# Node phases rebalanced: row-scaling and gamma multiplies split between the Vector and GpSimd engines, with longer stage lags in the first normalisation pipeline

A Trainium2 kernel in raw Bass, reviewed for correctness before it was run.

## The reference

~~~python
import numpy as np
import jax
import jax.numpy as jnp
def _softmax(x, axis=-1):
    return jax.nn.softmax(x, axis=axis)
def _gelu(x):
    return jax.nn.gelu(x, approximate=True)
def _silu(x):
    return jax.nn.silu(x)
def _sigmoid(x):
    return jax.nn.sigmoid(x)
def _layernorm(x, axis=-1, eps=1e-05):
    m = jnp.mean(x, axis=axis, keepdims=True)
    v = jnp.var(x, axis=axis, keepdims=True)
    return (x - m) / jnp.sqrt(v + eps)
def _scatter_add(tgt, idx, src, axis=0):
    return tgt.at[idx].add(src)
def _segment_sum(src, seg, n):
    return jax.ops.segment_sum(src, seg, n)
kernel_name = 'mk_gnn_resnorm_d2_gnn_r32_b55eda'
def setup_inputs(seed: int=0):
    np.random.seed(seed)
    _w = jnp.asarray
    def _rec_inputs():
        import jax
        import jax.numpy as jnp
        _gk = jax.random.key(seed)
        x = -0.0004942 + 1 * jax.random.normal(jax.random.fold_in(_gk, 1), (30000, 128), jnp.float32)
        src = jax.random.randint(jax.random.fold_in(_gk, 2), (30000,), 0, 30000, jnp.int32)
        dst = jnp.minimum((30000 * jax.random.uniform(jax.random.fold_in(_gk, 3), (30000,)) ** 2.0).astype(jnp.int32), 29999)
        _o = jnp.argsort(dst, stable=True)
        src = src[_o]
        dst = dst[_o]
        node_vec1 = jax.random.uniform(jax.random.fold_in(_gk, 13), (30000, 1), jnp.float32, 0.0, 0.999994)
        return (x, src, dst, node_vec1)
    x, src, dst, node_vec1 = _rec_inputs()
    def _L0_gnn_setup():
        import jax, jax.numpy as jnp
        import numpy as np
        N = 30000
        E = 15000
        D_IN = 128
        D_OUT = 128
        EPS = 1e-05
        key = jax.random.key(seed)
        ks = jax.random.split(key, 5)
        h = jax.random.normal(ks[0], (N, D_IN), jnp.float32)
        snorm_n = jax.random.uniform(ks[1], (N, 1), jnp.float32)
        W_fc = jax.random.normal(ks[2], (D_OUT, D_IN), jnp.float32) / np.sqrt(D_IN)
        gamma = jnp.ones((D_OUT,), jnp.float32)
        beta = jnp.zeros((D_OUT,), jnp.float32)
        src = jax.random.randint(ks[3], (E,), 0, N, dtype=jnp.int32)
        dst = jax.random.randint(ks[4], (E,), 0, N, dtype=jnp.int32)
        return {'h': h, 'snorm_n': snorm_n, 'W_fc': W_fc, 'gamma': gamma, 'beta': beta, 'src': src, 'dst': dst}
    _L0_gnn_all = _L0_gnn_setup()
    _L0_gnn_in = {k: v for k, v in _L0_gnn_all.items() if k in ('W_fc', 'gamma', 'beta')}
    del _L0_gnn_all
    def _L1_gnn_setup():
        import jax, jax.numpy as jnp
        import numpy as np
        N_NODES = 50000
        N_EDGES = 25000
        H = 128
        LN_EPS = 1e-05
        key = jax.random.key(seed)
        ks = jax.random.split(key, 8)
        x = jax.random.normal(ks[0], (N_NODES, H), dtype=jnp.float32)
        edge_index = jax.random.randint(ks[1], (2, N_EDGES), 0, N_NODES, dtype=jnp.int64)
        W1 = jax.random.normal(ks[2], (2 * H, H), dtype=jnp.float32) * 0.02
        b1 = jnp.zeros((H,), dtype=jnp.float32)
        W2 = jax.random.normal(ks[3], (H, 1), dtype=jnp.float32) * 0.02
        b2 = jnp.zeros((1,), dtype=jnp.float32)
        gamma = jnp.ones((H,), dtype=jnp.float32)
        beta = jnp.zeros((H,), dtype=jnp.float32)
        return {'x': x, 'edge_index': edge_index, 'W1': W1, 'b1': b1, 'W2': W2, 'b2': b2, 'gamma': gamma, 'beta': beta}
    _L1_gnn_all = _L1_gnn_setup()
    _L1_gnn_in = {k: v for k, v in _L1_gnn_all.items() if k in ('W1', 'b1', 'W2', 'b2', 'gamma', 'beta')}
    del _L1_gnn_all
    return {'x': x, 'src': src, 'dst': dst, 'node_vec1': node_vec1, 'L0_gnn_W_fc': _L0_gnn_in['W_fc'], 'L0_gnn_gamma': _L0_gnn_in['gamma'], 'L0_gnn_beta': _L0_gnn_in['beta'], 'L1_gnn_W1': _L1_gnn_in['W1'], 'L1_gnn_b1': _L1_gnn_in['b1'], 'L1_gnn_W2': _L1_gnn_in['W2'], 'L1_gnn_b2': _L1_gnn_in['b2'], 'L1_gnn_gamma': _L1_gnn_in['gamma'], 'L1_gnn_beta': _L1_gnn_in['beta']}
def reference(x, src, dst, node_vec1, L0_gnn_W_fc, L0_gnn_gamma, L0_gnn_beta, L1_gnn_W1, L1_gnn_b1, L1_gnn_W2, L1_gnn_b2, L1_gnn_gamma, L1_gnn_beta):
    import jax
    import jax.numpy as jnp
    def _L0_gnn_ref(h, snorm_n, W_fc, gamma, beta, src, dst):
        import jax, jax.numpy as jnp
        import numpy as np
        N = 30000
        E = 15000
        D_IN = 128
        D_OUT = 128
        EPS = 1e-05
        z = h @ W_fc.T
        z_src = z[src]
        e = z_src * z[dst]
        m = jax.ops.segment_max(e, dst, num_segments=N)
        ex = jnp.exp(e - m[dst])
        denom = jax.ops.segment_sum(ex, dst, num_segments=N)
        alpha = ex / denom[dst]
        hout = jax.ops.segment_sum(alpha * z_src, dst, num_segments=N)
        hout = hout * snorm_n
        mu = jnp.mean(hout, axis=0)
        var = jnp.var(hout, axis=0)
        hout = (hout - mu) * jax.lax.rsqrt(var + EPS) * gamma + beta
        return jax.nn.elu(hout)
    def _L1_gnn_ref(x, edge_index, W1, b1, W2, b2, gamma, beta):
        import jax, jax.numpy as jnp
        import numpy as np
        N_NODES = 50000
        N_EDGES = 25000
        H = 128
        LN_EPS = 1e-05
        src = edge_index[0]
        tgt = edge_index[1]
        edge_feat = jnp.concatenate([x[src], x[tgt]], axis=1)
        h = jax.nn.relu(edge_feat @ W1 + b1)
        w = jax.nn.sigmoid(h @ W2 + b2)[:, 0]
        agg = jax.ops.segment_sum(w[:, None] * x[src], tgt, num_segments=x.shape[0])
        attended = x + agg
        mu = jnp.mean(attended, axis=-1, keepdims=True)
        var = jnp.mean(jnp.square(attended - mu), axis=-1, keepdims=True)
        out = (attended - mu) * jax.lax.rsqrt(var + LN_EPS) * gamma + beta
        return out
    edge_index = jnp.stack([src, dst])
    x = _layernorm(x + _L0_gnn_ref(x, node_vec1, L0_gnn_W_fc, L0_gnn_gamma, L0_gnn_beta, src, dst), axis=-1)
    x = _layernorm(x + _L1_gnn_ref(x, edge_index, L1_gnn_W1, L1_gnn_b1, L1_gnn_W2, L1_gnn_b2, L1_gnn_gamma, L1_gnn_beta), axis=-1)
    return x
_drawn_inputs = setup_inputs
def setup_inputs(seed=0):
    import zlib
    import numpy as np
    out = dict(_drawn_inputs(seed))
    spreads = {'L0_gnn_gamma': (1.0, 0.2),
     'L0_gnn_beta': (0.0, 0.1),
     'L1_gnn_b1': (0.0, 0.8),
     'L1_gnn_gamma': (1.0, 0.2),
     'L1_gnn_beta': (0.0, 0.1)}
    factors = {'L1_gnn_W1': 8.0, 'L1_gnn_W2': 8.0}
    for name, (base, spread) in spreads.items():
        noise = np.random.default_rng([zlib.crc32(name.encode()), seed]).standard_normal(out[name].shape)
        drawn = base * np.exp(spread * noise) if base else spread * noise
        out[name] = jnp.asarray(drawn.astype(out[name].dtype))
    for name, factor in factors.items():
        out[name] = (out[name] * factor).astype(out[name].dtype)
    return out
~~~

## The kernel before

This version passed the check below.

Parts that the change does not touch are left out, as marked.

~~~python
from contextlib import ExitStack
import concourse.bass as bass
from concourse import mybir
F32 = mybir.dt.float32
BF16 = mybir.dt.bfloat16
I32 = mybir.dt.int32
FP16 = mybir.dt.float16
ALU = mybir.AluOpType
ACT = mybir.ActivationFunctionType
P = 128
EPS = 1e-5
N_CONSTS = 12
BN_STEPS = 6
X_PARTS = 5
X_FROM = 3
ZERO_FIRST = 25
ZERO_STEP = 5
BANK_PAIR = [0, 2, 4, 6, 2]
ACT_NORM_FROM = 3
LN_EXP_TABLES = 6
BIG = 1.6e38
PEELED = 3
ROWS = 125
TPC = 4
CHUNK = ROWS * TPC
ESLOTS = 3
BEHIND = 2 * ESLOTS
NPART = 120
TPN = 5
WINDOW = 4
WARM = 7
NSLOTS = 5
STORE_LAG = 8
def later(k, n):
    return not isinstance(k, int) or k >= n
def pipeline(eng, count, slots, *stages):
    def step(k, u, i):
        for lag, fn in stages:
            if later(k, lag) and (not isinstance(k, int) or k - lag < count):
                fn(k - lag, (u - lag) % slots, i + (u - lag) // slots)
    for k in range(PEELED * slots):
        step(k, k % slots, k // slots)
    with eng.Fori(PEELED, count // slots) as i:
        for u in range(slots):
            step(i * slots + u, u, i)
    for k in range(count, count + max(lag for lag, _ in stages)):
        step(k, k % slots, k // slots)
def loads_done(i):
    return 16 * (i + 1)
def gnn_two_layers(nc, x, src, dst, snorm, w_fc, gamma0, beta0, w1, b1, w2, b2, gamma1, beta1, out):
    N, D = x.shape
    E = src.shape[0]
    assert N == E and D == P and E % (CHUNK * ESLOTS) == 0
    EC = E // CHUNK
    ET = E // ROWS
    PER_PART = N // NPART
    NCH = PER_PART // TPN
    EROWS = E // NPART
    HALVES = EROWS // ROWS
    assert PER_PART == HALVES * ROWS and WINDOW == TPC and TPC == ESLOTS + 1
    assert HALVES == 2 and NCH % NSLOTS == 0 and PER_PART * NPART == N
    keep_dram = nc.dram_tensor("keep_scratch", (E,), BF16, kind="Internal").ap()
    gate_dram = nc.dram_tensor("gate_scratch", (E,), BF16, kind="Internal").ap()
    hout_dram = nc.dram_tensor("hout_scratch", (N, D), F32, kind="Internal").ap()
    x1_dram = nc.dram_tensor("x1_scratch", (N, D), F32, kind="Internal").ap()
    agg_dram = nc.dram_tensor("agg_scratch", (N, D), F32, kind="Internal").ap()
    rel_dram = nc.dram_tensor("rel_scratch", (E,), FP16, kind="Internal").ap()
    first_dram = nc.dram_tensor("first_scratch", (ET,), I32, kind="Internal").ap()
    def node_chunk(table, c):
        return table[bass.ds(c * TPN * NPART, TPN * NPART), :].rearrange("(j p) f -> p j f", p=NPART)
    with ExitStack() as ctx:
        def sb(name, shape, dt=F32):
            return ctx.enter_context(nc.sbuf_tensor(name, shape, dt))
        def sem(name):
            return ctx.enter_context(nc.semaphore(name))
        def sems(name, n):
            return [sem(f"{name}{i}") for i in range(n)]
        psum = ctx.enter_context(nc.psum_tensor("psum", [P, 8 * 512], F32))
        banks = [psum[:, 512 * i:512 * (i + 1)] for i in range(8)]
        CW = TPN * D
# ... lines 81 to 87 left out
        ARENA = 18270
# ... lines 89 to 96 left out
        SRC, DST, END = range(3)
# ... lines 98 to 120 left out
        A = carve([EROWS] * 12)
# ... lines 122 to 128 left out
        ZER = max(TPN, TPC) * D
        HSLOTS = 3
        HALF_CHUNK = CHUNK // 2
        V = carve([TPC * D] * 9 + [CHUNK] * 11 + [CHUNK + 1] + [CHUNK // 2] * 2 * ESLOTS + [ZER] + [WINDOW * HALF_CHUNK] * HSLOTS + [WINDOW * D])
# ... lines 133 to 144 left out
        NV = carve([TPN * D] * (4 * NSLOTS) + [2 * NCH * 6] + [NSLOTS * TPN * 6] * 2 + [NSLOTS * TPN * 2] * 2 + [NSLOTS * TPN] * 4)
# ... lines 146 to 178 left out
        def by_width(eng, edge_pass):
            is_narrow = eng.value_load(flag[0:1, 0:1], min_val=0, max_val=1)
            with eng.If(is_narrow == 1):
                edge_pass(True)
            with eng.Else():
                edge_pass(False)
# ... lines 185 to 189 left out
                scattered=sems(f"scattered{n}_", ESLOTS), staged=sem(f"staged{n}"),
                turned=sem(f"turned{n}"), copied=sem(f"copied{n}"), product=sem(f"product{n}"),
                zs_copied=sem(f"zs_copied{n}"), weight=sem(f"weight{n}"), y_turned=sem(f"y_turned{n}"),
                y_rows=sem(f"y_rows{n}"), y_ready=sem(f"y_ready{n}"), logit=sem(f"logit{n}"),
                rel=sems(f"rel{n}_", ESLOTS), onehot=sem(f"onehot{n}"), window_copied=sem(f"window_copied{n}"), window_used=sem(f"window_used{n}"))
        L0, L1 = edge_sems(0), edge_sems(1)
        e_ready, carry_ready, gmax_ready, delta_ready = (sem(s) for s in ("e_ready", "carry_ready", "gmax_ready", "delta_ready"))
        act_step, exps_ready, w_ready, den_ready, num_ready = (sem(s) for s in ("act_step", "exps_ready", "w_ready", "den_ready", "num_ready"))
        rec_ready, ln_ready = sem("rec_ready"), sem("ln_ready")
        msg_ready = sem("msg_ready")
        hout_loaded = sems("hout_loaded", NSLOTS)
        kept = sem("kept")
        scaled, node_turned, stats0 = sem("scaled"), sem("node_turned"), sem("stats0")
        bn_step, bn_log, bn_root = sem("bn_step"), sem("bn_log"), sem("bn_root")
        x_loaded = sems("x_loaded", NSLOTS)
        neg_ready, exp_ready, elu_ready, elu_turned, s_ready = (
            sem(s) for s in ("neg_ready", "exp_ready", "elu_ready", "elu_turned", "s_ready"))
        norm_dve, norm_act = sem("norm_dve"), sem("norm_act")
        n1 = {s: sem("n1_" + s) for s in ("st", "mv", "log", "rs", "mb")}
        x1_stored = sem("x1_stored")
        agg_loaded = sems("agg_loaded", NSLOTS)
        out_stored = sems("out_stored", NSLOTS)
        n2 = {s: sem("n2_" + s) for s in ("att", "xb", "t", "s", "stA", "mvA", "logA", "rsA", "mbA", "normA", "stB", "mvB", "logB", "rsB", "mbB", "normB")}
        @block.sync
        def _(sp):
            col = lambda v: v.rearrange("(p o) -> p o", o=1)
            loads = [(src_i, src.rearrange("(p j) -> p j", p=NPART)),
                     (dst_i, dst.rearrange("(p j) -> p j", p=NPART)),
                     (w_fc_sb[:, :], w_fc), (w1_sb[:, :, :], w1.rearrange("(a k) h -> k a h", a=2)),
                     (w2_col[:, :], w2), (b1_col, col(b1)), (b2_col, b2.partition_broadcast(P)),
                     (g0_col, col(gamma0)), (be0_col, col(beta0)),
                     (g1_row[:, :], gamma1.partition_broadcast(NPART)),
                     (be1_row[:, :], beta1.partition_broadcast(NPART)),
                     (snorm_in[:, :, :], snorm.rearrange("(q h p) o -> q h (p o)", h=HALVES, p=NPART))]
            assert len(loads) == N_CONSTS
# ... lines 225 to 242 left out
            def gate_load(L, table, used, zero, narrow):
                def step(k, u, i):
                    if narrow:
                        if later(k, ESLOTS):
                            sp.wait_ge(L["onehot"], 2 * (k - ESLOTS + 1))
                            sp.nop(nofuse=True)
                        sp.dma_start(rel_t[u], rel_dram[bass.ds(k * CHUNK, CHUNK)].partition_broadcast(NPART)).then_inc(L["rel"][u], 16)
                    if later(k, ESLOTS):
                        sp.wait_ge(used, k - ESLOTS + 1)
                        sp.nop(nofuse=True)
                    sp.dma_start(gate_t[u][:, 0:CHUNK], table[bass.ds(k * CHUNK, CHUNK)].partition_broadcast(P)).then_inc(L["gates"][u], 16)
                    if narrow and zero is not None and isinstance(k, int) and X_FROM <= k < X_FROM + X_PARTS:
                        c, w = k - X_FROM, PER_PART // X_PARTS
                        sp.dma_start(node_table[0:NPART, c * w * D:(c + 1) * w * D].rearrange("p (t f) -> p t f", f=D),
                                     x[c * w * NPART:(c + 1) * w * NPART, :].rearrange("(t p) f -> p t f", p=NPART)).then_inc(x_resident, 16)
                    if zero is not None:
                        sp.dma_start(zero[bass.ds(k * CHUNK, CHUNK), :].rearrange("(p t) f -> p t f", t=TPN),
                                     zeros[0:CHUNK // TPN, 0:CW].rearrange("p (t f) -> p t f", f=D)).then_inc(agg_zeroed, 16)
                return step
            sp.wait_ge(flag_step, 2)
            by_width(sp, lambda narrow: pipeline(sp, EC, ESLOTS, (0, gate_load(L0, gate_dram, gmax_ready, agg_dram, narrow))))
            for u in range(ESLOTS):
                sp.wait_ge(L0["scattered"][u], 16 * TPC * (EC // ESLOTS))
            def hout_load(c, u, i):
                if later(c, NSLOTS):
                    sp.wait_ge(scaled, c - NSLOTS + 1)
                sp.dma_start(nx[u], node_chunk(hout_dram, c)).then_inc(hout_loaded[u], 16)
            pipeline(sp, NCH, NSLOTS, (0, hout_load))
            def x_load(c, u, i):
                if later(c, NSLOTS):
                    sp.wait_ge(s_ready, c - NSLOTS + 1)
                sp.dma_start(nx[u], node_chunk(x, c)).then_inc(x_loaded[u], 16)
            sp.wait_ge(scaled, NCH)
            def x1_store(c, u, i):
                sp.wait_ge(norm_dve, c + 1)
                sp.wait_ge(norm_act, c + 1)
                sp.dma_start(node_chunk(x1_dram, c), node_rows(c)).then_inc(x1_stored, 16)
            pipeline(sp, NCH, NSLOTS, (0, x_load), (STORE_LAG, x1_store))
            by_width(sp, lambda narrow: pipeline(sp, EC, ESLOTS, (0, gate_load(L1, keep_dram, L1["y_ready"], None, narrow))))
            for u in range(ESLOTS):
                sp.wait_ge(L1["scattered"][u], 16 * TPC * (EC // ESLOTS))
            def agg_load(c, u, i):
                if later(c, NSLOTS):
                    sp.wait_ge(n2["normA"], c - NSLOTS + 1)
                sp.dma_start(nx[u], node_chunk(agg_dram, c)).then_inc(agg_loaded[u], 16)
            def out_store(c, u, i):
                sp.wait_ge(n2["normB"], c + 1)
                sp.dma_start(node_chunk(out, c), no[u]).then_inc(out_stored[u], 16)
            pipeline(sp, NCH, NSLOTS, (0, agg_load), (STORE_LAG, out_store))
            for u in range(NSLOTS):
                sp.wait_ge(out_stored[u], 16 * (NCH // NSLOTS))
        @block.gpsimd
        def _(pool):
# ... lines 296 to 303 left out
            def gather(L, table, k, u, i, narrow):
                if later(k, ESLOTS):
                    pool.wait_ge(L["turned"], k - ESLOTS + 1)
                    pool.nop(nofuse=True)
                if later(k, BEHIND + ESLOTS):
                    pool.wait_ge(L["scattered"][u], (i - BEHIND // ESLOTS) * 16 * TPC)
                pool.tensor_copy(idx_now[0:ROWS, u, :, :],
                                 idx_all[0:ROWS, bass.ds(k, 1), :, :].rearrange("r o n t -> r (o n) t")).then_inc(L["staged"], 1)
                pool.wait_ge(L["staged"], k + 1)
                pool.nop(nofuse=True)
                ends = [(SRC, rows_s)] + [(DST, rows_d)] * gathers_dst(L, k, narrow)
                for t in range(TPC):
                    for n, rows in ends:
                        pool.indirect_dma_start(
                            out=rows[u][0:ROWS, t, :], out_offset=None, in_=table,
                            in_offset=bass.IndirectOffsetOnAxis(ap=idx_now[0:ROWS, u, n, t:t + 1], axis=0),
                        ).then_inc(L["gathered"][u], 16)
            def scatter(L, table, k, u):
                pool.wait_ge(L["y_rows"], k + 1)
                pool.nop(nofuse=True)
                for t in range(TPC):
                    pool.indirect_dma_start(
                        out=table, out_offset=bass.IndirectOffsetOnAxis(ap=idx_now[0:ROWS, u, END, t:t + 1], axis=0),
                        in_=rows_y[u][0:ROWS, t, :], in_offset=None, bounds_check=N - 1, oob_is_err=False,
                    ).then_inc(L["scattered"][u], 16)
# ... lines 329 to 338 left out
                        scatter(L, result, i * ESLOTS + u - BEHIND, u)
                for k in range(EC, EC + BEHIND):
                    u = k % ESLOTS
                    pool.wait_ge(L["scattered"][u], (k // ESLOTS - BEHIND // ESLOTS) * 16 * TPC)
                    pool.tensor_copy(idx_now[0:ROWS, u, END, :], idx_all[0:ROWS, k, END, :]).then_inc(L["staged"], 1)
                    pool.wait_ge(L["staged"], k + 1)
                    scatter(L, result, k - BEHIND, u)
            pool.wait_ge(idx_ready, 3)
            pool.wait_ge(gates_stored, 48)
            pool.wait_ge(max_turned, 2)
            pool.wait_ge(flag_step, 2)
            by_width(pool, lambda narrow: edge_pass(L0, x, hout_dram, hout_zeroed, NCH, narrow))
            def add_exp(c, u, i):
                pool.wait_ge(exp_ready, c + 1)
                pool.tensor_tensor(relu_c[u], relu_c[u], exp_c[u], ALU.add).then_inc(elu_ready, 1)
            pipeline(pool, NCH, NSLOTS, (0, add_exp))
            pool.wait_ge(x1_stored, 16 * NCH)
            by_width(pool, lambda narrow: edge_pass(L1, x1_dram, agg_dram, agg_zeroed, EC, narrow))
            def add_rows(c, u, i):
                pool.wait_ge(agg_loaded[u], loads_done(i))
                pool.nop(nofuse=True)
                pool.tensor_tensor(nx[u], nx[u], node_rows(c), ALU.add).then_inc(n2["att"], 1)
                if later(c, NSLOTS):
                    pool.wait_ge(n2["mvB"], c - NSLOTS + 1)
                    pool.nop(nofuse=True)
                pool.tensor_tensor(ne[u], node_rows(c), be1_row[:, :].unsqueeze(1).to_broadcast([NPART, TPN, D]), ALU.add).then_inc(n2["xb"], 1)
            def times_gamma(c, u, i):
                pool.wait_ge(n2["normA"], c + 1)
                pool.nop(nofuse=True)
                pool.tensor_tensor(nv[u], nv[u], g1_row[:, :].unsqueeze(1).to_broadcast([NPART, TPN, D]), ALU.mult).then_inc(n2["t"], 1)
            pipeline(pool, NCH, NSLOTS, (0, add_rows), (2, times_gamma))
        @block.tensor
        def _(pe):
            pe.wait_ge(ident_ready, 1)
            pe.wait_ge(consts, 16 * N_CONSTS)
            pe.wait_ge(tables, 3)
            for n, tab in enumerate((src_f, dst_f, end_f)):
                for h in range(HALVES):
                    mm = pe.transpose(banks[n][0:ROWS, h * NPART:(h + 1) * NPART],
                                      tab[:, h * ROWS:(h + 1) * ROWS], ident[0:NPART, 0:NPART])
                mm.then_inc(idx_turned, 1)
            pe.transpose(banks[3][:, 0:P], w_fc_sb[:, :], ident[:, :]).then_inc(idx_turned, 1)
# ... lines 381 to 385 left out
            def expand(L, narrow):
                def stage(k, u, i):
                    if not narrow:
                        return
                    if gathers_dst(L, k, narrow):
                        pe.nop(nofuse=True).then_inc(L["window_used"], TPC)
                        return
                    if later(k, ESLOTS):
# ... lines 394 to 428 left out
            def products0(k, u, i):
                pe.wait_ge(L0["copied"], k + 1)
                if later(k, 1):
                    pe.wait_ge(L0["zs_copied"], k)
                    pe.wait_ge(e_ready, k)
                pe.matmul(banks[2][:, 0:CHUNK], w_fcT[:, :], xsT, start=True, stop=True)
                pe.matmul(banks[3][:, 0:CHUNK], w_fcT[:, :], xdT, start=True, stop=True).then_inc(L0["product"], 1)
            pe.wait_ge(idx_ready, 4)
            pe.wait_ge(flag_step, 2)
            pe.wait_ge(first_ready, 16)
            by_width(pe, lambda narrow: pipeline(pe, EC, ESLOTS, (2, products0), (4, turn_back(L0, [y_t] * ESLOTS)),
                                                 (1, turn(L0, narrow)), (1, expand(L0, narrow))))
            def turn_nodes(c, u, i):
                pe.wait_ge(scaled, c + 1)
                if later(c, 2):
                    pe.wait_ge(kept, c - 1)
                pair = BANK_PAIR[u]
                for j in range(TPN):
                    mm = pe.transpose(banks[pair + j // 3][:, (j % 3) * NPART:(j % 3 + 1) * NPART],
                                      nv[u][:, j, :], ident[0:NPART, 0:NPART])
                mm.then_inc(node_turned, 1)
            pe.wait_ge(L0["y_rows"], EC)
            pipeline(pe, NCH, NSLOTS, (0, turn_nodes))
            def turn_elu(c, u, i):
                pe.wait_ge(elu_ready, c + 1)
                if later(c, 2):
                    pe.wait_ge(s_ready, c - 1)
                pair = BANK_PAIR[u]
                for j in range(TPN):
                    at = pair * 512 + j * D
                    mm = pe.transpose(psum[0:NPART, at:at + D], relu_c[u][:, j * NPART:(j + 1) * NPART], ident[:, :])
                mm.then_inc(elu_turned, 1)
            pipeline(pe, NCH, NSLOTS, (0, turn_elu))
            def hidden1(k, u, i):
                pe.wait_ge(L1["copied"], k + 1)
                if later(k, 1):
                    pe.wait_ge(L1["zs_copied"], k)
                pe.matmul(banks[2][:, 0:CHUNK], w1_sb[:, 0, :], xsT, start=True, stop=False)
                pe.matmul(banks[2][:, 0:CHUNK], w1_sb[:, 1, :], xdT, start=False, stop=True).then_inc(L1["product"], 1)
            def logit1(k, u, i):
                pe.wait_ge(L1["zs_copied"], k + 1)
                if later(k, 1):
                    pe.wait_ge(L1["weight"], k)
                pe.matmul(banks[3][:, 0:CHUNK], w2_wide[:, :], hid, start=True, stop=True).then_inc(L1["logit"], 1)
            pe.wait_ge(s_ready, NCH)
            by_width(pe, lambda narrow: pipeline(pe, EC, ESLOTS, (2, hidden1), (3, turn_back(L1, aggT)), (1, turn(L1, narrow)),
                                                 (2, logit1), (1, expand(L1, narrow))))
        @block.scalar
        def _(act):
# ... lines 478 to 487 left out
            def copy_windows(L, narrow):
                def stage(k, u, i):
                    if not narrow:
                        return
                    if gathers_dst(L, k, narrow):
                        act.nop(nofuse=True).then_inc(L["window_copied"], TPC)
                        return
                    if L is L0 and isinstance(k, int) and k == WARM:
# ... lines 496 to 500 left out
                    for t, first in enumerate(firsts):
                        if later(k, 1):
                            act.wait_ge(L["window_used"], (k - 1) * TPC + t + 1)
                            act.nop(nofuse=True)
                        act.copy(window[t], node_table[0:NPART, bass.ds(first * D, WINDOW * D)]).then_inc(L["window_copied"], 1)
                return stage
            def copy_in(L, free, narrow):
# ... lines 508 to 552 left out
            def keep_cols(c, u, i):
                act.wait_ge(node_turned, c + 1)
                pair = BANK_PAIR[u]
                act.copy(node_table[:, bass.ds(c * CW, 3 * NPART)], banks[pair][:, 0:3 * NPART])
                act.copy(node_table[:, bass.ds(c * CW + 3 * NPART, 2 * NPART)], banks[pair + 1][:, 0:2 * NPART]).then_inc(kept, 1)
            pipeline(act, NCH, NSLOTS, (0, keep_cols))
            act.wait_ge(bn_step, 1)
            act.activation(sd_col, mv0[:, 1:2], ACT.Ln, bias=eps_col).then_inc(bn_log, 1)
            act.wait_ge(bn_log, 1)
            act.activation(rs_col, sd_col, ACT.Exp, scale=-0.5).then_inc(bn_root, 1)
            act.wait_ge(bn_step, BN_STEPS)
            def elu(c, u, i):
                if later(c, NSLOTS):
                    act.wait_ge(elu_turned, c - NSLOTS + 1)
# ... lines 567 to 569 left out
                act.activation(exp_c[u], exp_c[u], ACT.Exp, scale=-1.0).then_inc(exp_ready, 1)
            def root(mv, rs, ready, log_done, done):
                def stage(c, u, i):
                    act.wait_ge(ready, c + 1)
                    act.activation(rs[:, u, :], mv[:, u, :, 1:2].rearrange("p j o -> p (j o)"), ACT.Ln, bias=eps_n[:, :]).then_inc(log_done, 1)
                    act.wait_ge(log_done, c + 1)
                    act.activation(rs[:, u, :], rs[:, u, :], ACT.Exp, scale=-0.5).then_inc(done, 1)
                return stage
            def norm_x1(c, u, i):
                act.wait_ge(n1["mb"], c + 1)
                for j in range(ACT_NORM_FROM, TPN):
                    row = node_row(c, j)
                    a = act.activation(row, row, ACT.Identity, bias=mbA[:, u, j:j + 1], scale=rsA[:, u, j:j + 1])
                a.then_inc(norm_act, 1)
            pipeline(act, NCH, NSLOTS, (0, elu), (1, root(mvA, rsA, n1["mv"], n1["log"], n1["rs"])), (2, norm_x1))
            def relu1(k, u, i):
                act.wait_ge(L1["product"], k + 1)
                if later(k, 1):
                    act.wait_ge(L1["logit"], k)
                act.activation(hid, banks[2][:, 0:CHUNK], ACT.Relu, bias=b1_col).then_inc(L1["zs_copied"], 1)
            def sigmoid1(k, u, i):
                act.wait_ge(L1["logit"], k + 1)
                if later(k, 1):
                    act.wait_ge(msg_ready, k)
                act.activation(att_w, banks[3][:, 0:CHUNK], ACT.Sigmoid, bias=b2_col).then_inc(L1["weight"], 1)
            act.wait_ge(x1_stored, 16 * NCH)
            by_width(act, lambda narrow: pipeline(act, EC, ESLOTS, (2, relu1), (3, copy_rows(L1)), (2, sigmoid1), (1, copy_in(L1, msg_ready, narrow)),
                                                  (0, copy_windows(L1, narrow))))
            load_ln_exp()
            def norm_a(c, u, i):
                act.wait_ge(n2["mbA"], c + 1)
                if later(c, NSLOTS):
                    act.wait_ge(n2["normB"], c - NSLOTS + 1)
                for j in range(TPN):
                    last = act.activation(nv[u][:, j, :], nx[u][:, j, :], ACT.Identity, bias=mbA[:, u, j:j + 1], scale=rsA[:, u, j:j + 1])
                last.then_inc(n2["normA"], 1)
            def norm_b(c, u, i):
                act.wait_ge(n2["mbB"], c + 1)
                if later(c, NSLOTS):
                    act.wait_ge(out_stored[u], 16 * i)
                for j in range(TPN):
                    last = act.activation(no[u][:, j, :], nv[u][:, j, :], ACT.Identity, bias=mbB[:, u, j:j + 1], scale=rsB[:, u, j:j + 1])
                last.then_inc(n2["normB"], 1)
            pipeline(act, NCH, NSLOTS, (0, root(mvA, rsA, n2["mvA"], n2["logA"], n2["rsA"])), (1, norm_a),
                     (3, root(mvB, rsB, n2["mvB"], n2["logB"], n2["rsB"])), (4, norm_b))
        @block.vector
        def _(dve):
# ... lines 617 to 625 left out
            dve.wait_ge(tables, 2)
            dve.scalar_tensor_tensor(out=end_f, in0=same_f, scalar=float(N), in1=dst_f, op0=ALU.mult, op1=ALU.add).then_inc(tables, 1)
            dve.tensor_tensor(keep_b, dst_i, prv_i, ALU.is_equal).then_inc(tables, 1)
            dve.tensor_scalar(gate_b, same_f, 2 * BIG, -BIG, ALU.mult, ALU.add).then_inc(tables, 1)
            dve.tensor_copy(w2_wide[:, :], w2_col[:, 0:1].to_broadcast([P, P])).then_inc(tables, 1)
            for n, first in ((SRC, 0), (DST, 0), (END, BEHIND)):
                dve.wait_ge(idx_turned, n + 1)
# ... lines 633 to 654 left out
            dve.tensor_tensor(rel_f.rearrange("p (h r) -> p h r", h=HALVES), dst_f.rearrange("p (h r) -> p h r", h=HALVES),
                              first_node.unsqueeze(2).to_broadcast([NPART, HALVES, ROWS]), ALU.subtract).then_inc(rel_ready, 1)
            dve.wait_ge(rel_ready, 2)
            dve.tensor_copy(rel_h, rel_f).then_inc(rel_ready, 1)
# ... lines 659 to 675 left out
            def make_onehot(L, narrow):
                def stage(k, u, i):
                    if not narrow:
                        return
                    dve.wait_ge(L["rel"][u], loads_done(i))
                    if gathers_dst(L, k, narrow):
                        dve.nop(nofuse=True).then_inc(L["onehot"], 2)
                        return
                    for half in range(2):
                        if later(k, 2 - half):
                            dve.wait_ge(L["window_used"], (2 * k + half - HSLOTS + 1) * (TPC // 2))
                        dve.tensor_tensor(onehot[(2 * u + half) % HSLOTS],
                                          rel_t[u][:, half * HALF_CHUNK:(half + 1) * HALF_CHUNK].unsqueeze(1).to_broadcast([NPART, WINDOW, HALF_CHUNK]),
                                          win_f[:, :].unsqueeze(2).to_broadcast([NPART, WINDOW, HALF_CHUNK]), ALU.is_equal).then_inc(L["onehot"], 1)
                return stage
            def running_max0(k, u, i):
                dve.wait_ge(L0["zs_copied"], k + 1)
                if later(k, 1):
                    dve.wait_ge(num_ready, k)
                dve.tensor_tensor(e_t, banks[3][:, 0:CHUNK], zsT, ALU.mult).then_inc(e_ready, 1)
                if later(k, 1):
                    dve.wait_ge(gmax_ready, k)
                    dve.tensor_copy(gmax[:, 0:1], gmax[:, CHUNK:CHUNK + 1]).then_inc(carry_ready, 1)
                dve.wait_ge(e_ready, k + 1)
                dve.wait_ge(carry_ready, k + 1)
                dve.wait_ge(L0["gates"][u], loads_done(i))
                dve.tensor_tensor_scan(gmax[:, 1:CHUNK + 1], e_t, gate_t[u][:, 0:CHUNK], gmax[:, 0:1], ALU.max, ALU.min).then_inc(gmax_ready, 1)
                dve.wait_ge(gmax_ready, k + 1)
                dve.tensor_tensor(delta, e_t, gmax[:, 0:CHUNK], ALU.subtract).then_inc(delta_ready, 1)
            def sums0(k, u, i):
                dve.wait_ge(exps_ready, k + 1)
                dve.tensor_tensor(e_t, ex_t, zsT, ALU.mult).then_inc(w_ready, 1)
                if later(k, 1):
                    dve.wait_ge(num_ready, k)
# ... lines 710 to 712 left out
                dve.wait_ge(sums_carried, k + 1)
                dve.tensor_tensor_scan(den, c_t, ex_t, carry[:, 0:1], ALU.mult, ALU.add).then_inc(den_ready, 1)
                dve.wait_ge(w_ready, k + 1)
                dve.tensor_tensor_scan(num, c_t, e_t, carry[:, 1:2], ALU.mult, ALU.add).then_inc(num_ready, 1)
            def divide0(k, u, i):
                dve.wait_ge(rec_ready, k + 1)
                if later(k, 1):
                    dve.wait_ge(L0["y_turned"], k)
                dve.wait_ge(num_ready, k + 1)
                dve.tensor_tensor(y_t, num, rec_t, ALU.mult).then_inc(L0["y_ready"], 1)
            by_width(dve, lambda narrow: pipeline(dve, EC, ESLOTS, (2, running_max0), (3, divide0), (0, make_onehot(L0, narrow)), (2, sums0)))
            HALF = TPN * NPART // 2
            def stats(c, u, i):
                dve.wait_ge(kept, c + 1)
                for h in range(2):
                    last = dve.bn_stats(st0[:, bass.ds(2 * c + h, 1), :].rearrange("p o s -> p (o s)"),
                                        node_table[:, bass.ds(c * CW + h * HALF, HALF)])
                last.then_inc(stats0, 1)
            def scale_rows(c, u, i):
                dve.wait_ge(hout_loaded[u], loads_done(i))
                if later(c, NSLOTS):
                    dve.wait_ge(node_turned, c - NSLOTS + 1)
                dve.tensor_tensor(nv[u], nx[u], snorm_sb[:, bass.ds(c * TPN, TPN)].unsqueeze(2).to_broadcast([NPART, TPN, D]), ALU.mult).then_inc(scaled, 1)
            pipeline(dve, NCH, NSLOTS, (0, scale_rows), (2, stats))
            dve.wait_ge(stats0, NCH)
            dve.bn_aggr(mv0, st0[:, :, :].rearrange("p c s -> p (c s)")).then_inc(bn_step, 1)
            dve.wait_ge(bn_root, 1)
            dve.tensor_tensor(a_col, g0_col, rs_col, ALU.mult).then_inc(bn_step, 1)
            dve.wait_ge(bn_step, 2)
            dve.tensor_tensor(ma_col, mv0[:, 0:1], a_col, ALU.mult).then_inc(bn_step, 1)
            dve.wait_ge(bn_step, 3)
            dve.tensor_tensor(b_col, be0_col, ma_col, ALU.subtract).then_inc(bn_step, 1)
            dve.wait_ge(bn_step, 4)
            dve.tensor_scalar(na_col, a_col, -1.0, None, ALU.mult).then_inc(bn_step, 1)
            dve.tensor_scalar(nb_col, b_col, -1.0, None, ALU.mult).then_inc(bn_step, 1)
            dve.wait_ge(kept, NCH)
            def row_stats(rows, st, mv, c, u, st_sem, mv_sem):
                for j in range(TPN):
                    last = dve.bn_stats(st[:, u, j, :], rows[j])
                last.then_inc(st_sem, 1)
                dve.wait_ge(st_sem, c + 1)
                dve.nop(nofuse=True)
                for j in range(TPN):
                    last = dve.bn_aggr(mv[:, u, j, :], st[:, u, j, :])
                last.then_inc(mv_sem, 1)
            def shift(mv, rs, mb, rs_sem, mb_sem):
                def stage(c, u, i):
                    dve.wait_ge(rs_sem, c + 1)
                    dve.scalar_tensor_tensor(out=mb[:, u, :], in0=mv[:, u, :, 0:1].rearrange("p j o -> p (j o)"), scalar=-1.0,
                                             in1=rs[:, u, :], op0=ALU.mult, op1=ALU.mult).then_inc(mb_sem, 1)
                return stage
            def finish_rows(c, u, i):
                dve.wait_ge(elu_turned, c + 1)
                dve.wait_ge(x_loaded[u], loads_done(i))
                pair = BANK_PAIR[u]
                dve.scalar_tensor_tensor(out=node_rows(c), in0=psum[0:NPART, pair * 512:pair * 512 + CW].rearrange("p (j f) -> p j f", f=D),
                                         scalar=-1.0, in1=nx[u], op0=ALU.add, op1=ALU.add).then_inc(s_ready, 1)
                dve.wait_ge(s_ready, c + 1)
                if later(c, NSLOTS):
                    dve.wait_ge(norm_act, c - NSLOTS + 1)
                dve.nop(nofuse=True)
                row_stats([node_row(c, j) for j in range(TPN)], stA, mvA, c, u, n1["st"], n1["mv"])
            def norm_rows(c, u, i):
                dve.wait_ge(n1["mb"], c + 1)
                for j in range(ACT_NORM_FROM):
                    row = node_row(c, j)
                    a = dve.tensor_scalar(row, row, rsA[:, u, j:j + 1], mbA[:, u, j:j + 1], ALU.mult, ALU.add)
                a.then_inc(norm_dve, 1)
            pipeline(dve, NCH, NSLOTS, (0, finish_rows), (1, shift(mvA, rsA, mbA, n1["rs"], n1["mb"])), (1, norm_rows))
            def step1(k, u, i):
                dve.wait_ge(L1["weight"], k + 1)
                if later(k, 1):
                    dve.wait_ge(L1["y_ready"], k)
                dve.tensor_tensor(msg, att_w, xsT, ALU.mult).then_inc(msg_ready, 1)
                dve.wait_ge(msg_ready, k + 1)
                dve.wait_ge(L1["gates"][u], loads_done(i))
                if later(k, ESLOTS):
                    dve.wait_ge(L1["y_turned"], k - ESLOTS + 1)
                dve.tensor_tensor_scan(aggT[u], gate_t[u][:, 0:CHUNK], msg,
                                       0.0 if not later(k, 1) else aggT[(u - 1) % ESLOTS][:, CHUNK - 1:CHUNK], ALU.mult, ALU.add).then_inc(L1["y_ready"], 1)
            by_width(dve, lambda narrow: pipeline(dve, EC, ESLOTS, (0, make_onehot(L1, narrow)), (2, step1)))
            def stats_a(c, u, i):
                dve.wait_ge(n2["att"], c + 1)
                row_stats([nx[u][:, j, :] for j in range(TPN)], stA, mvA, c, u, n2["stA"], n2["mvA"])
            def stats_b(c, u, i):
                dve.wait_ge(n2["xb"], c + 1)
                dve.wait_ge(n2["t"], c + 1)
                dve.tensor_tensor(nv[u], nv[u], ne[u], ALU.add).then_inc(n2["s"], 1)
                dve.wait_ge(n2["s"], c + 1)
                row_stats([nv[u][:, j, :] for j in range(TPN)], stB, mvB, c, u, n2["stB"], n2["mvB"])
            pipeline(dve, NCH, NSLOTS, (0, stats_a), (1, shift(mvA, rsA, mbA, n2["rsA"], n2["mbA"])),
                     (3, stats_b), (4, shift(mvB, rsB, mbB, n2["rsB"], n2["mbB"])))
_INS = ["x", "src", "dst", "node_vec1", "L0_gnn_W_fc", "L0_gnn_gamma", "L0_gnn_beta", "L1_gnn_W1", "L1_gnn_b1",
        "L1_gnn_W2", "L1_gnn_b2", "L1_gnn_gamma", "L1_gnn_beta"]
def kernel(**inputs):
    import numpy as _np
    import concourse.bacc as _bacc
    from concourse import mybir as _mybir
    from concourse.bass_utils import run_bass_kernel_spmd as _run
    nc = _bacc.Bacc("TRN2", target_bir_lowering=False, num_devices=1)
    arrays, args = {}, []
    for name in _INS:
        a = _np.ascontiguousarray(inputs[name])
        arrays[f"in_{name}"] = a
        args.append(nc.dram_tensor(f"in_{name}", a.shape, _mybir.dt.from_np(a.dtype), kind="ExternalInput").ap())
    out = nc.dram_tensor("out_0", inputs["x"].shape, _mybir.dt.float32, kind="ExternalOutput").ap()
# ... lines 819 to 822 left out
~~~

## The change

The change shortens the node-wise phases by sharing elementwise work between VectorE and GpSimd. In the snorm scaling, VectorE takes the first `DVE_ROWS` of the five rows in a chunk and GpSimd, otherwise idle there, takes the rest under a new semaphore `scaled_rest`. In the last phase GpSimd multiplies only `GAMMA_ROWS` rows by gamma, and VectorE does the other two under `t_rest` just before it adds the residual. In the first normalisation, the root, shift and normalise stages run one chunk later.

~~~diff
--- before.py
+++ after.py
@@ -29,8 +29,10 @@
 TPN = 5
 WINDOW = 4
 WARM = 7
 NSLOTS = 5
+DVE_ROWS = 3
+GAMMA_ROWS = 3
 STORE_LAG = 8
 def later(k, n):
     return not isinstance(k, int) or k >= n
 def pipeline(eng, count, slots, *stages):
@@ -198,9 +200,9 @@
         rec_ready, ln_ready = sem("rec_ready"), sem("ln_ready")
         msg_ready = sem("msg_ready")
         hout_loaded = sems("hout_loaded", NSLOTS)
         kept = sem("kept")
-        scaled, node_turned, stats0 = sem("scaled"), sem("node_turned"), sem("stats0")
+        scaled, scaled_rest, node_turned, stats0 = sem("scaled"), sem("scaled_rest"), sem("node_turned"), sem("stats0")
         bn_step, bn_log, bn_root = sem("bn_step"), sem("bn_log"), sem("bn_root")
         x_loaded = sems("x_loaded", NSLOTS)
         neg_ready, exp_ready, elu_ready, elu_turned, s_ready = (
             sem(s) for s in ("neg_ready", "exp_ready", "elu_ready", "elu_turned", "s_ready"))
@@ -208,9 +210,9 @@
         n1 = {s: sem("n1_" + s) for s in ("st", "mv", "log", "rs", "mb")}
         x1_stored = sem("x1_stored")
         agg_loaded = sems("agg_loaded", NSLOTS)
         out_stored = sems("out_stored", NSLOTS)
-        n2 = {s: sem("n2_" + s) for s in ("att", "xb", "t", "s", "stA", "mvA", "logA", "rsA", "mbA", "normA", "stB", "mvB", "logB", "rsB", "mbB", "normB")}
+        n2 = {s: sem("n2_" + s) for s in ("att", "xb", "t", "t_rest", "s", "stA", "mvA", "logA", "rsA", "mbA", "normA", "stB", "mvB", "logB", "rsB", "mbB", "normB")}
         @block.sync
         def _(sp):
             col = lambda v: v.rearrange("(p o) -> p o", o=1)
             loads = [(src_i, src.rearrange("(p j) -> p j", p=NPART)),
@@ -265,15 +267,17 @@
                 sp.wait_ge(L0["scattered"][u], 16 * TPC * (EC // ESLOTS))
             def hout_load(c, u, i):
                 if later(c, NSLOTS):
                     sp.wait_ge(scaled, c - NSLOTS + 1)
+                    sp.wait_ge(scaled_rest, c - NSLOTS + 1)
                 sp.dma_start(nx[u], node_chunk(hout_dram, c)).then_inc(hout_loaded[u], 16)
             pipeline(sp, NCH, NSLOTS, (0, hout_load))
             def x_load(c, u, i):
                 if later(c, NSLOTS):
                     sp.wait_ge(s_ready, c - NSLOTS + 1)
                 sp.dma_start(nx[u], node_chunk(x, c)).then_inc(x_loaded[u], 16)
             sp.wait_ge(scaled, NCH)
+            sp.wait_ge(scaled_rest, NCH)
             def x1_store(c, u, i):
                 sp.wait_ge(norm_dve, c + 1)
                 sp.wait_ge(norm_act, c + 1)
                 sp.dma_start(node_chunk(x1_dram, c), node_rows(c)).then_inc(x1_stored, 16)
@@ -347,8 +351,17 @@
             pool.wait_ge(gates_stored, 48)
             pool.wait_ge(max_turned, 2)
             pool.wait_ge(flag_step, 2)
             by_width(pool, lambda narrow: edge_pass(L0, x, hout_dram, hout_zeroed, NCH, narrow))
+            def scale_rest(c, u, i):
+                pool.wait_ge(hout_loaded[u], loads_done(i))
+                if later(c, NSLOTS):
+                    pool.wait_ge(node_turned, c - NSLOTS + 1)
+                pool.nop(nofuse=True)
+                pool.tensor_tensor(nv[u][:, DVE_ROWS:TPN, :], nx[u][:, DVE_ROWS:TPN, :],
+                                   snorm_sb[:, bass.ds(c * TPN + DVE_ROWS, TPN - DVE_ROWS)].unsqueeze(2).to_broadcast([NPART, TPN - DVE_ROWS, D]),
+                                   ALU.mult).then_inc(scaled_rest, 1)
+            pipeline(pool, NCH, NSLOTS, (0, scale_rest))
             def add_exp(c, u, i):
                 pool.wait_ge(exp_ready, c + 1)
                 pool.tensor_tensor(relu_c[u], relu_c[u], exp_c[u], ALU.add).then_inc(elu_ready, 1)
             pipeline(pool, NCH, NSLOTS, (0, add_exp))
@@ -364,9 +377,10 @@
                 pool.tensor_tensor(ne[u], node_rows(c), be1_row[:, :].unsqueeze(1).to_broadcast([NPART, TPN, D]), ALU.add).then_inc(n2["xb"], 1)
             def times_gamma(c, u, i):
                 pool.wait_ge(n2["normA"], c + 1)
                 pool.nop(nofuse=True)
-                pool.tensor_tensor(nv[u], nv[u], g1_row[:, :].unsqueeze(1).to_broadcast([NPART, TPN, D]), ALU.mult).then_inc(n2["t"], 1)
+                pool.tensor_tensor(nv[u][:, 0:GAMMA_ROWS, :], nv[u][:, 0:GAMMA_ROWS, :],
+                                   g1_row[:, :].unsqueeze(1).to_broadcast([NPART, GAMMA_ROWS, D]), ALU.mult).then_inc(n2["t"], 1)
             pipeline(pool, NCH, NSLOTS, (0, add_rows), (2, times_gamma))
         @block.tensor
         def _(pe):
             pe.wait_ge(ident_ready, 1)
@@ -439,8 +453,9 @@
             by_width(pe, lambda narrow: pipeline(pe, EC, ESLOTS, (2, products0), (4, turn_back(L0, [y_t] * ESLOTS)),
                                                  (1, turn(L0, narrow)), (1, expand(L0, narrow))))
             def turn_nodes(c, u, i):
                 pe.wait_ge(scaled, c + 1)
+                pe.wait_ge(scaled_rest, c + 1)
                 if later(c, 2):
                     pe.wait_ge(kept, c - 1)
                 pair = BANK_PAIR[u]
                 for j in range(TPN):
@@ -580,9 +595,9 @@
                 for j in range(ACT_NORM_FROM, TPN):
                     row = node_row(c, j)
                     a = act.activation(row, row, ACT.Identity, bias=mbA[:, u, j:j + 1], scale=rsA[:, u, j:j + 1])
                 a.then_inc(norm_act, 1)
-            pipeline(act, NCH, NSLOTS, (0, elu), (1, root(mvA, rsA, n1["mv"], n1["log"], n1["rs"])), (2, norm_x1))
+            pipeline(act, NCH, NSLOTS, (0, elu), (2, root(mvA, rsA, n1["mv"], n1["log"], n1["rs"])), (3, norm_x1))
             def relu1(k, u, i):
                 act.wait_ge(L1["product"], k + 1)
                 if later(k, 1):
                     act.wait_ge(L1["logit"], k)
@@ -731,9 +746,10 @@
             def scale_rows(c, u, i):
                 dve.wait_ge(hout_loaded[u], loads_done(i))
                 if later(c, NSLOTS):
                     dve.wait_ge(node_turned, c - NSLOTS + 1)
-                dve.tensor_tensor(nv[u], nx[u], snorm_sb[:, bass.ds(c * TPN, TPN)].unsqueeze(2).to_broadcast([NPART, TPN, D]), ALU.mult).then_inc(scaled, 1)
+                dve.tensor_tensor(nv[u][:, 0:DVE_ROWS, :], nx[u][:, 0:DVE_ROWS, :],
+                                  snorm_sb[:, bass.ds(c * TPN, DVE_ROWS)].unsqueeze(2).to_broadcast([NPART, DVE_ROWS, D]), ALU.mult).then_inc(scaled, 1)
             pipeline(dve, NCH, NSLOTS, (0, scale_rows), (2, stats))
             dve.wait_ge(stats0, NCH)
             dve.bn_aggr(mv0, st0[:, :, :].rearrange("p c s -> p (c s)")).then_inc(bn_step, 1)
             dve.wait_ge(bn_root, 1)
@@ -777,9 +793,9 @@
                 for j in range(ACT_NORM_FROM):
                     row = node_row(c, j)
                     a = dve.tensor_scalar(row, row, rsA[:, u, j:j + 1], mbA[:, u, j:j + 1], ALU.mult, ALU.add)
                 a.then_inc(norm_dve, 1)
-            pipeline(dve, NCH, NSLOTS, (0, finish_rows), (1, shift(mvA, rsA, mbA, n1["rs"], n1["mb"])), (1, norm_rows))
+            pipeline(dve, NCH, NSLOTS, (0, finish_rows), (2, shift(mvA, rsA, mbA, n1["rs"], n1["mb"])), (2, norm_rows))
             def step1(k, u, i):
                 dve.wait_ge(L1["weight"], k + 1)
                 if later(k, 1):
                     dve.wait_ge(L1["y_ready"], k)
@@ -794,10 +810,14 @@
             def stats_a(c, u, i):
                 dve.wait_ge(n2["att"], c + 1)
                 row_stats([nx[u][:, j, :] for j in range(TPN)], stA, mvA, c, u, n2["stA"], n2["mvA"])
             def stats_b(c, u, i):
+                dve.wait_ge(n2["normA"], c + 1)
+                dve.tensor_tensor(nv[u][:, GAMMA_ROWS:TPN, :], nv[u][:, GAMMA_ROWS:TPN, :],
+                                  g1_row[:, :].unsqueeze(1).to_broadcast([NPART, TPN - GAMMA_ROWS, D]), ALU.mult).then_inc(n2["t_rest"], 1)
                 dve.wait_ge(n2["xb"], c + 1)
                 dve.wait_ge(n2["t"], c + 1)
+                dve.wait_ge(n2["t_rest"], c + 1)
                 dve.tensor_tensor(nv[u], nv[u], ne[u], ALU.add).then_inc(n2["s"], 1)
                 dve.wait_ge(n2["s"], c + 1)
                 row_stats([nv[u][:, j, :] for j in range(TPN)], stB, mvB, c, u, n2["stB"], n2["mvB"])
             pipeline(dve, NCH, NSLOTS, (0, stats_a), (1, shift(mvA, rsA, mbA, n2["rsA"], n2["mbA"])),
~~~

## The check

The check is the build for the chip, then a run in the instruction-level simulator with its race detector on. The run must end, and the outputs must be finite and agree with the reference within bounds. The ways it can end:

A. it passes
B. a data race: two accesses to the same memory (SBUF, PSUM or DRAM) that nothing orders, a PSUM bank conflict among them
C. a semaphore race: a wait that different increments can meet, or an increment or clear that is not ordered with a wait and can change what the wait sees
D. deadlock or hang: instructions wait on each other for ever, whether the build finds the cycle, the simulator stops, or the run times out
E. NaN or inf turns up in an output or on the way
F. wrong values: finite, but they differ from the reference by more than the check allows
G. a read of memory that was never written or still holds another tile's data, or an access out of bounds
H. the build refuses the kernel: no space, an operand or instruction that the hardware rules do not allow, or a check of the builder such as low-precision accumulation
I. the chip stops the program with an error

## The review, before the run

Counts used: `NCH` = 250 / 5 = 50 and `NSLOTS` = 5. Each pipeline has 15 peeled steps, seven loop trips of five, and a tail as long as its largest lag.

**`nx` in the scaling phase.** It now has two readers. `hout_load` refills a slot only after `sp.wait_ge(scaled, c - NSLOTS + 1)` and the same wait on `scaled_rest`. The switch to `x_load` waits for both at `NCH`. Both semaphores rise by one per chunk to 50. `hout_loaded[u]` cannot run ahead to 16·(i+2) while either reader still needs 16·(i+1), so no wait is met by the wrong DMA.

**`nv` in the scaling phase.** VectorE writes rows 0:3 and GpSimd rows 3:5, which are disjoint and together cover all five. `turn_nodes` waits for both at c + 1. Both writers wait `node_turned` at c − 4 before reusing the slot.

**Arena reuse.** `nv` shares storage with edge-pass buffers, and GpSimd now writes it. GpSimd's first write waits on `hout_loaded[u]`. SP issues that load after the full count of every `L0["scattered"]`. Each scatter follows `y_rows`, hence ACT's last copy, PE's `turn_back(EC-1)` and VectorE's `divide0(EC-1)`. Those are last in their pipelines, so all earlier edge-pass reads are covered. This is the ordering the VectorE write already depended on.

**`snorm_sb` on GpSimd.** Its producer is in omitted lines. Whichever compute engine wrote it did so before its edge pass, and the same chain reaches GpSimd. The operands are SBUF tensors, so the rule that GpSimd has no PSUM access (the Trainium skill, PSUM page) holds. The slice `c * TPN + DVE_ROWS`, width 2, ends at 49·5 + 5 = 250, in bounds.

**Gamma split.** `stats_b` waits `normA` before touching rows 3:5. GpSimd waits `normA` before rows 0:3. The add waits `xb`, `t` and `t_rest`, so all five rows are scaled once. `norm_a(c+5)` waits `normB`, which follows `mbB` and therefore the add. `g1_row` is loaded under `consts` with other constants VectorE uses, and does not change.

**Lag change, reuse of small tables.** VectorE runs `finish_rows(k)`, `shift(k-2)`, `norm_rows(k-2)`. ACT runs `elu(k)`, `root(k-2)`, `norm_x1(k-3)`.
- `mvA[u]` is rewritten by `finish_rows(c+5)`, after `shift(c)` at step c + 2, which waited for `root(c)`.
- `rsA[u]` is rewritten by `root(c+5)`, which waits `mv` from VectorE step c + 5, after `norm_rows(c)`. ACT's own read at step c + 3 is covered too, since `finish_rows(c+5)` waited `norm_act` ≥ c + 1 before it raised that `mv`.
- `mbA[u]` is rewritten by `shift(c+5)` at step c + 7. `finish_rows(c+5)` already waited `norm_act` ≥ c + 1.

**Deadlock in the longer pipeline.** `finish_rows(k)` needs `norm_x1(k-5)`, at ACT step k − 2. That needs `shift(k-5)`, at VectorE step k − 3. That needs `root(k-5)`, at ACT step k − 3, which needs `finish_rows(k-5)`. No edge points to a later step, and all of these lie before step k. `x1_store` lags by 8, so `x_load(k)` follows only the store of chunk k − 9. The tails drain to chunk 49: VectorE ends at step 51 and ACT at 52.

**Deadlock elsewhere.** `scale_rest(c)` needs only the load and `node_turned` for c − 5. `add_exp` comes after all 50 trips, and `elu` needs the batch statistics anyway. `stats_b(c)` at VectorE step c + 3 needs `norm_a(c)` at ACT step c + 1.

**Entry to layer 1.** One-hot buffers overlap the small statistics tables. Their first write waits for `rel`, whose DMA SP issues after `norm_dve` and `norm_act` reach 50. The longer lag stays inside that guard.

**Numerics and shapes.** The fp32 products are the same, broadcast to [120, 3, 128] and [120, 2, 128]. All operands start at partition 0. Two semaphores are added.

The least trusted place is GpSimd's new write to `nv` straight after the edge pass, because its arena ordering rests in part on `hout_loaded`; the chain above closes it.

Chances: A 90%, B 4%, C 1%, D 2%, E 0.5%, F 1%, G 0.5%, H 1%, I 0%.

Forecast: A.

## The result

The version passed the check.

## Which parts matter

Each of these was run through the same check:

- the change without its part at lines 276 to 351 (from `def x1_store(c, u, i):`) of the kernel before: deadlocked ("DeadlockException: Deadlock detected! / simulate(): machine quiescent with 47 timeline(s) still parked — deadlock: /   core 0 I-2151: parked on SemWait { wait: SyncWait { sync_type: semaphore, id: 204, ant_name: Some("exp_ready"), wait_mode: sem_ge_imm, wait_value: Some(1), wait_reg: None }, receive_overhead_ns: 35 }")

## Why

**What the run decides.** The variant left out two insertions. One is `sp.wait_ge(scaled_rest, NCH)`, which stands just before `def x1_store`. The other is the whole `scale_rest` pipeline, which stands just before `def add_exp`. It kept the waits on `scaled_rest` in `hout_load` and `turn_nodes`. Nothing then increments `scaled_rest`.

The tool names a wait on `exp_ready` for value 1. The only such wait printed is GpSimd's `pool.wait_ge(exp_ready, c + 1)` at c = 0, which in the variant comes right after the layer-0 edge pass. It is raised by ScalarE's `elu(0)`, which in ScalarE's code comes after all of `keep_cols`.

`keep_cols(0)` needs `node_turned` ≥ 1 from `turn_nodes(0)` on TensorE. By the code, that stage stands at `pe.wait_ge(scaled_rest, c + 1)` with c = 0; the printed message does not show that wait. So this is a starved wait, not a cycle, and the reported line is downstream of it. In the full version `scale_rest` runs 50 trips and raises the semaphore to 50, which meets every wait.

**`nx` in the scaling phase.** The slot has two readers, VectorE and GpSimd. `hout_load` waits for both at c − 4 before a refill. `x_load` does not wait on its first five chunks, so only the two waits at `NCH` protect those slots. The last `hout_load` (c = 49) proves only that `scaled_rest` reached 45. Without the wait at `NCH`, a load of `x` could overwrite rows that GpSimd was still reading for chunks 47 to 49, a race (not run separately).

**`nv` in the scaling phase.** Rows 0:3 and 3:5 are disjoint and cover all five. TensorE waits for both halves before it transposes, and both writers wait `node_turned` at c − 4. Dropping `pe.wait_ge(scaled_rest, c + 1)` would let TensorE read rows 3:5 too early (not run).

**Start of GpSimd's writes.** GpSimd's edge pass precedes `scale_rest` in code, and `hout_loaded` follows the full count of `L0["scattered"]`. That orders its first write after the edge-pass chain. Part of the arena layout is in lines left out, so the overlap itself is not visible.

**Gamma split.** VectorE waits `normA`, multiplies rows 3:5, then waits `t_rest` before the add over all rows. The Trainium skill's VectorE page says the pipeline drain does not make a same-engine read-after-write safe, so this wait is not decoration. Waiting on `t` alone would leave the add unordered with VectorE's own product (not run).

**Longer lags.** `finish_rows(k)` needs `norm_x1(k-5)`, which now sits at ScalarE step k − 2. `norm_x1(k-5)` needs `shift(k-5)` at VectorE step k − 3, and that needs `root(k-5)` at ScalarE step k − 3. All lie before step k. The largest lag is 3 against five slots, and the waits on `n1["rs"]`, `n1["mv"]` and `norm_act` put each rewrite of `mvA`, `rsA` and `mbA` after its readers.

**Not settled.** No variant tests the gamma split, the lags or the single waits. The variant shows that the increments are needed, not that each wait is. No timing is shown.

## On a chip

The pass leaves the speed on a chip open. The Trainium skill's SBUF page says a VectorE instruction with two SBUF inputs contends with a GpSimd instruction that reads SBUF, under an exclusive lock, so the two halves of each split may partly take turns. That rests on the skill page; no chip run is shown.

## The review in hindsight

The forecast was right. The deciding step was to treat `scaled_rest` as a second full reader-and-writer semaphore: the review followed it through `hout_load`, the switch to `x_load` and `turn_nodes`, and counted one increment per chunk to 50. The run with that producer removed shows that at least one of the kept waits binds, since the machine stopped.

The lag analysis also named steps instead of relying on the change being symmetrical, for example `norm_x1(k-5)` at ScalarE step k − 2. No run isolates that part, so the pass agrees with it without testing it alone.

One limit is that the statements on arena overlap, such as one-hot buffers over the small statistics tables, depend on layout lines that are left out. The ordering argument holds whether or not those buffers overlap.

## What to carry to other kernels

When a second engine takes part of a producer's work, find every consumer and every slot refill that waited on the first semaphore and add the second one there, the switch to the next phase included. Then check that the new producer makes as many increments as those waits need, because a missing producer stalls the machine and the tool may report a wait several engines downstream. When part of the work moves onto the engine that also consumes it, keep a wait or an explicit drain between the two instructions, since the VectorE pipeline drain does not order a read after a write.
